# Edge-chunk sums split over two partition halves: paired TensorE products, a two-half accumulator, a doubled first weight, and window starts loaded straight from the per-row table

A Trainium2 kernel in raw Bass, reviewed for correctness before it was run.

## The reference

~~~python
import numpy as np
import jax
import jax.numpy as jnp
def _softmax(x, axis=-1):
    return jax.nn.softmax(x, axis=axis)
def _gelu(x):
    return jax.nn.gelu(x, approximate=True)
def _silu(x):
    return jax.nn.silu(x)
def _sigmoid(x):
    return jax.nn.sigmoid(x)
def _layernorm(x, axis=-1, eps=1e-05):
    m = jnp.mean(x, axis=axis, keepdims=True)
    v = jnp.var(x, axis=axis, keepdims=True)
    return (x - m) / jnp.sqrt(v + eps)
def _scatter_add(tgt, idx, src, axis=0):
    return tgt.at[idx].add(src)
def _segment_sum(src, seg, n):
    return jax.ops.segment_sum(src, seg, n)
kernel_name = 'mk_gnn_resnorm_d1_gnn_r8_4a25e2'
def setup_inputs(seed: int=0):
    np.random.seed(seed)
    _w = jnp.asarray
    def _rec_inputs():
        import jax
        import jax.numpy as jnp
        _gk = jax.random.key(seed)
        x = -0.0005121 + 1.001 * jax.random.normal(jax.random.fold_in(_gk, 1), (12500, 64), jnp.float32)
        src = jax.random.randint(jax.random.fold_in(_gk, 2), (400000,), 0, 12500, jnp.int32)
        dst = jnp.minimum((12500 * jax.random.uniform(jax.random.fold_in(_gk, 3), (400000,)) ** 2.0).astype(jnp.int32), 99999)
        _o = jnp.argsort(dst, stable=True)
        src = src[_o]
        dst = dst[_o]
        edge_attr_64 = -8.16379e-05 + 0.999858 * jax.random.normal(jax.random.fold_in(_gk, 12), (400000, 64), jnp.float32)
        return (x, src, dst, edge_attr_64)
    x, src, dst, edge_attr_64 = _rec_inputs()
    def _L0_gnn_setup():
        import jax, jax.numpy as jnp
        import numpy as np
        N_NODES = 6250
        N_EDGES = 200000
        HID = 64
        key = jax.random.key(seed)
        ks = jax.random.split(key, 8)
        node_feat = jax.random.normal(ks[0], (N_NODES, HID), dtype=jnp.float32)
        edge_feat = jax.random.normal(ks[1], (N_EDGES, HID), dtype=jnp.float32)
        src = jax.random.randint(ks[2], (N_EDGES,), 0, N_NODES, dtype=jnp.int32)
        dst = jax.random.randint(ks[3], (N_EDGES,), 0, N_NODES, dtype=jnp.int32)
        s1 = 1.0 / np.sqrt(HID)
        s2 = 1.0 / np.sqrt(2 * HID)
        W1 = jax.random.uniform(ks[4], (HID, 2 * HID), jnp.float32, -s1, s1)
        b1 = jax.random.uniform(ks[5], (2 * HID,), jnp.float32, -s1, s1)
        W2 = jax.random.uniform(ks[6], (2 * HID, HID), jnp.float32, -s2, s2)
        b2 = jax.random.uniform(ks[7], (HID,), jnp.float32, -s2, s2)
        return {'node_feat': node_feat, 'edge_feat': edge_feat, 'src': src, 'dst': dst, 'W1': W1, 'b1': b1, 'W2': W2, 'b2': b2}
    _L0_gnn_all = _L0_gnn_setup()
    _L0_gnn_in = {k: v for k, v in _L0_gnn_all.items() if k in ('W1', 'b1', 'W2', 'b2')}
    del _L0_gnn_all
    return {'x': x, 'src': src, 'dst': dst, 'edge_attr_64': edge_attr_64, 'L0_gnn_W1': _L0_gnn_in['W1'], 'L0_gnn_b1': _L0_gnn_in['b1'], 'L0_gnn_W2': _L0_gnn_in['W2'], 'L0_gnn_b2': _L0_gnn_in['b2']}
def reference(x, src, dst, edge_attr_64, L0_gnn_W1, L0_gnn_b1, L0_gnn_W2, L0_gnn_b2):
    import jax
    import jax.numpy as jnp
    def _L0_gnn_ref(node_feat, edge_feat, src, dst, W1, b1, W2, b2):
        import jax, jax.numpy as jnp
        import numpy as np
        N_NODES = 6250
        N_EDGES = 200000
        HID = 64
        msg = node_feat[src] + edge_feat
        agg = jax.ops.segment_sum(msg, dst, num_segments=node_feat.shape[0])
        h = jax.nn.relu(agg @ W1 + b1)
        return h @ W2 + b2
    x = _layernorm(x + _L0_gnn_ref(x, edge_attr_64, src, dst, L0_gnn_W1, L0_gnn_b1, L0_gnn_W2, L0_gnn_b2), axis=-1)
    return x
_drawn_inputs = setup_inputs
def setup_inputs(seed=0):
    import zlib
    import numpy as np
    out = dict(_drawn_inputs(seed))
    spreads = {}
    factors = {'L0_gnn_b1': 3.143}
    for name, (base, spread) in spreads.items():
        noise = np.random.default_rng([zlib.crc32(name.encode()), seed]).standard_normal(out[name].shape)
        drawn = base * np.exp(spread * noise) if base else spread * noise
        out[name] = jnp.asarray(drawn.astype(out[name].dtype))
    for name, factor in factors.items():
        out[name] = (out[name] * factor).astype(out[name].dtype)
    return out
~~~

## The kernel before

This version passed the check below.

Parts that the change does not touch are left out, as marked.

~~~python
import math
import numpy as np
from collections import namedtuple
from contextlib import ExitStack
import concourse.bass as bass
from concourse import mybir
P = 128
LN_EPS = 1e-5
PARTS = 3
TOP = 256
CROWS = 84
FINE = 16
RARE = 1e-7
Unit = namedtuple("Unit", "first width nodes block row passes")
Slot = namedtuple("Slot", "group col n width key_cols pieces")
Piece = namedtuple("Piece", "unit at cols opens closes")
def rare_above(mean, cap):
    if mean >= cap:
        return False
    term, total, k = math.exp(-mean + (cap + 1) * math.log(mean) - math.lgamma(cap + 2)), 0.0, cap + 1
    while term > 1e-30:
        total, k = total + term, k + 1
        term *= mean / k
    return total <= RARE
def plan(n_nodes, n_edges, counted, hi):
# ... lines 26 to 76 left out
    return units, slots, windows, ranges
def within(value, top):
    return value if isinstance(value, int) else value.with_bounds(min_val=0, max_val=top)
def timeline(units, slots, groups, gathered, counted):
    cost = [x.n * (195 + 92 * x.width) + 500 for x in slots]
    S, total = len(slots), sum(cost)
    FIRST, LAST = 90.0, 36.0 + 6.8 * gathered + 1.4 * groups
    begin, run = [], 0
    for c in cost:
        begin.append(FIRST + (LAST - FIRST) * run / total)
        run += c
    chunk = (LAST - 36.0) / gathered
    gathers_at = [[] for _ in range(S + 1)]
# ... lines 90 to 105 left out
def build(nc, x, src, dst, edge_attr, w1, b1, w2, b2, out):
    f32, i32, i16, bf16 = mybir.dt.float32, mybir.dt.int32, mybir.dt.int16, mybir.dt.bfloat16
    f16 = mybir.dt.float16
    ALU, ACT, AX = mybir.AluOpType, mybir.ActivationFunctionType, mybir.AxisListType
    N, D = x.shape
    E = src.shape[0]
    HID = w1.shape[1]
    TILES = 5
    CHUNK = P * TILES
    NCH = E // CHUNK
    ROWS = NCH // TILES
    ROW = TILES * CHUNK
    RT = TILES * TILES
    CCH = CROWS * TILES
    GCH = NCH - CCH
    COUNTED = CCH * CHUNK
    assert NCH * CHUNK == E and ROWS * TILES == NCH and ROWS <= P
    SHIFT = 6
    WIN = 1 << SHIFT
    NWIN = -(-N // WIN)
    width_of = lambda kind, i: WIN
    HI = -(-N // P)
    LOG_P = P.bit_length() - 1
    FH = 8
    FN = FH * P
    FB = N // FN
    FREST = HI - FB * FH
    LAST = N - (HI - 1) * P
    AGG = max(HI * P, N + WIN)
    assert FB % 2 == 0 and FREST == 2 and FREST * P <= 512
    FINES = ROW // FINE
    CFINE = CROWS * FINES
    UNITS, SLOTS, WINDOWS, RANGES = plan(N, E, COUNTED, HI)
    NU, NS, GROUPS = len(UNITS), len(SLOTS), len(RANGES)
    BLOCKS = UNITS[-1].block + 1
    assert UNITS[-1].first + UNITS[-1].nodes <= N and BLOCKS >= 4 and GROUPS <= P
    SPAN = max(b - a for a, b in RANGES)
    REC = 3 * FINE
    RUN = P // FINE
    PAD = max(0, max(RANGES[r // P][1] + RUN * j + RUN for r, (_, _, j) in enumerate(WINDOWS)) - CFINE)
    assert PAD <= 5 * P
    DENSE = [u for u, x in enumerate(UNITS) if max(x.passes) * P > TOP]
    LIST = GROUPS * P
    BLOCK_UNITS = [[u for u, x in enumerate(UNITS) if x.block == b] for b in range(BLOCKS)]
    BLOCK_ROWS = [sum(UNITS[u].nodes for u in us) for us in BLOCK_UNITS]
    BLOCK_NODE = [UNITS[us[0]].first for us in BLOCK_UNITS]
    UNIT_END = {p.unit: s for s, x in enumerate(SLOTS) for p in x.pieces if p.closes}
    BLOCK_END = [UNIT_END[us[-1]] for us in BLOCK_UNITS]
    PIECES = [(s, k) for s, x in enumerate(SLOTS) for k in range(len(x.pieces))]
    SLOT_PIECES = [sum(len(x.pieces) for x in SLOTS[:s + 1]) for s in range(NS)]
    UNIT_PIECES = {SLOTS[s].pieces[k].unit: n + 1 for n, (s, k) in enumerate(PIECES)}
    BANKS = 3
    GROUP_FIRST = [next(s for s, x in enumerate(SLOTS) if x.group == g) for g in range(GROUPS)]
    GROUP_LAST = [max(s for s, x in enumerate(SLOTS) if x.group == g) for g in range(GROUPS)]
    GATHERS_AT, JOBS_AT = timeline(UNITS, SLOTS, GROUPS, GCH, CCH)
    PLACE = {(kind, i): place for jobs in JOBS_AT for place, kind, i in jobs}
    at_slots = lambda pairs: {s: [g for t, g in pairs if t == s] for s in {t for t, _ in pairs}}
    EARLY_GROUPS = 2
    later = range(EARLY_GROUPS, GROUPS)
    SEARCH_LOAD = at_slots([(max(0, GROUP_FIRST[g] - 18), g) for g in later])
    SEARCH = at_slots([(max(0, GROUP_FIRST[g] - 11), g) for g in later])
    SUBTRACT = at_slots([(max(0, GROUP_FIRST[g] - 5), g) for g in later])
    TURN_TABLE = at_slots([(max(0, GROUP_FIRST[g] - 6), g) for g in later])
    MULTIPLY, TURN_SUMS, ADD_SUMS = {}, {}, {}
# ... lines 170 to 175 left out
        while to < NS and any(t in TURN_TABLE for t in range(to, to + 4)):
            to += 1
        TURN_SUMS.setdefault(to, []).append(b)
        ADD_SUMS.setdefault(min(to + 3, NS), []).append(b)
    XC = PARTS * D + 1
    LAG = 2
    AT_REGS = 16
    OSLOTS = 4
    RING = 3
    TABLES = 3
    GSLOTS, XSLOTS, CSLOTS = 8, 5, 6
    edge_v = edge_attr.rearrange("(c p j) f -> c p (j f)", p=P, j=TILES)
    src_v = src.rearrange("(t e) -> t e", t=ROWS)
# ... lines 189 to 192 left out
    record_dram = nc.dram_tensor("edge_records", (CFINE + PAD, REC), i16, kind="Internal").ap()
    most_dram = nc.dram_tensor("fine_most", (CFINE,), i16, kind="Internal").ap()
    chunk_dram = nc.dram_tensor("chunk_rows", (2, NCH), i32, kind="Internal").ap()
    with ExitStack() as ctx:
        def sb(name, shape, dt=f32):
            return ctx.enter_context(nc.sbuf_tensor(name, shape, dt))
        def sem(name):
            return ctx.enter_context(nc.semaphore(name))
        ident = sb("ident", [P, P])
        ident_h = sb("ident_h", [P, P], f16)
        iota_row = sb("iota_row", [P, WIN])
        iota_key = sb("iota_key", [P, 4 * HI], f16)
        iota_lo = sb("iota_lo", [P, P], f16)
        ones_b = sb("ones_b", [P, P], bf16)
        zeros_b = sb("zeros_b", [D, 1], bf16)
        lists = sb("lists", [P, AGG])
        agg = lists[0:D, :]
        counts = [sb(f"counts{k}", [P, HI * P], bf16) for k in range(2)]
        x_parts = sb("x_parts", [P, HI * XC], bf16)
        degrees = sb("degrees", [P, BLOCKS])
        over = sb("over", [P, len(DENSE)])
        rel_t = sb("rel_t", [P, NCH * TILES], i16)
        idx_t = sb("idx_t", [P, GCH * TILES], i32)
# ... lines 216 to 233 left out
        sums = sb("sums", [P, XC])
        most = sb("most", [ROWS, FINES], i16)
        least = sb("least", [ROWS, TILES])
        chunk_most = sb("chunk_most", [ROWS, TILES])
        span_i = sb("span_i", [ROWS, TILES], i32)
        chunk_out = sb("chunk_out", [ROWS, 2, TILES], i32)
        w1_sb = sb("w1_sb", [D, HID])
        w2_sb = sb("w2_sb", [HID, D])
        b1_sb = sb("b1_sb", [HID, 1])
        b2_sb = sb("b2_sb", [1, D])
        b2_parts = sb("b2_parts", [1, PARTS, D], bf16)
        eps = sb("eps", [P, 1])
        less_top = sb("less_top", [P, 1])
        zero = sb("zero", [P, 1])
        ones_f = sb("ones_f", [P, 1])
        signs = sb("signs", [P, 3])
        signs_row = sb("signs_row", [1, 4])
        redo_i = sb("redo_i", [1, 1], i32)
        extra_row, least_row = (lists[96:97, k * NCH:(k + 1) * NCH].bitcast(i32) for k in range(2))
        dst_i, src_i, rel = (lists[0:ROWS, k * ROW:(k + 1) * ROW] for k in range(3))
        dst_i, src_i = dst_i.bitcast(i32), src_i.bitcast(i32)
        stage = x_parts[0:ROWS, 0:HI * PARTS * D].bitcast(f32)
        src_f, hi_i = stage[:, 0:ROW], stage[:, ROW:2 * ROW].bitcast(i32)
        record_out = counts[0][0:CROWS, 0:FINES * REC].bitcast(f32).rearrange("t (b k) -> t b k", k=REC // 2)
        pad_out = onehot[0][:, 0:5 * REC // 2]
# ... lines 259 to 262 left out
        XH = HI // 2
# ... lines 264 to 275 left out
        counted_ps = ctx.enter_context(nc.psum_tensor("counted_ps", [P, 2048], f32))
# ... lines 277 to 281 left out
        chunk_ps = [ctx.enter_context(nc.psum_tensor(f"chunk_ps{k}", [P, 512], f32)) for k in range(2)]
        sums_ps = ctx.enter_context(nc.psum_tensor("sums_ps", [P, 512], f32))
        turn_ps = ctx.enter_context(nc.psum_tensor("turn_ps", [P, 512], f32))
# ... lines 285 to 324 left out
        TURNED = {"idx": (in_chunk(src_f), [count_ps[0][:, 0:512], count_ps[0][:, 512:1024]], 4),
                  "rel": (in_chunk(rel), [count_ps[1][:, 0:512], count_ps[1][:, 512:1024]], 4)}
        def turns(name):
            _, banks, per = TURNED[name]
            for g, k in enumerate(range(0, RT, per)):
                n = min(per, RT - k)
                yield k, n, banks[g % 2][:, 0:n * ROWS].rearrange("p (k t) -> p k t", k=n)
        NTURNS = {name: len(list(turns(name))) for name in TURNED}
        ADDED = {}
        for s in range(NS + 1):
            for place, _, _ in JOBS_AT[s]:
                if place >= LAG:
                    ADDED["chunk", place - LAG] = len(ADDED) + 1
            if s == NS:
                for place in range(NCH - LAG, NCH):
                    ADDED["chunk", place] = len(ADDED) + 1
            for b in ADD_SUMS.get(s, []):
                ADDED["block", b] = len(ADDED) + 1
        ALL_ADDED = len(ADDED)
        assert ALL_ADDED == NCH + BLOCKS
        LISTS = 0
        runs_of = []
        for r, (b, w, j) in enumerate(WINDOWS):
            if j == 0:
                t = 1
                while r + t < len(WINDOWS) and WINDOWS[r + t][2] == t:
                    t += 1
# ... lines 352 to 355 left out
        NLISTS = 2 * len(runs_of) + 2
        CONSTS = 9
        @block.sync
        def _(sp):
# ... lines 360 to 367 left out
            def load_most(g):
# ... lines 369 to 371 left out
                sp.dma_start(most_b[g % 2][:, 0:b - a],
                             most_dram[a:b].rearrange("(o n) -> o n", o=1).broadcast_to([P, b - a])).then_inc(most_in[g % 2], 16)
            for k in range(4):
                load_gathered(k)
            sp.wait_ge(lists_made, NLISTS)
            for k, of in enumerate((node_list, run_list)):
                sp.dma_start(list_i[k], of.rearrange("o (g p) -> o g p", g=GROUPS)).then_inc(lists_moved, 16)
            sp.wait_ge(consts_made, 1)
            sp.dma_start(record_dram[CFINE:CFINE + PAD, :].rearrange("(a b) k -> a (b k)", b=1),
                         pad_out[0:PAD, 0:REC // 2].bitcast(i16)).then_inc(records_out, 16)
            for k in range(4, GSLOTS):
                load_gathered(k)
            sp.dma_start(w1_sb[:, :], w1).then_inc(weights_in, 16)
            sp.dma_start(w2_sb[:, :], w2).then_inc(weights_in, 16)
            sp.dma_start(b1_sb[:, :], b1.rearrange("(h o) -> h o", o=1)).then_inc(weights_in, 16)
            sp.dma_start(b2_sb[:, :], b2.rearrange("(o f) -> o f", o=1)).then_inc(weights_in, 16)
            for i in range(CSLOTS):
                load_counted(i)
            sp.wait_ge(most_made, 1)
            sp.dma_start(most_dram.rearrange("(t k) -> t k", t=CROWS), most[0:CROWS, :]).then_inc(most_out, 16)
            sp.wait_ge(records_made, 2)
            sp.dma_start(record_dram[0:CFINE, :].rearrange("(t b) k -> t (b k)", t=CROWS),
                         counts[0][0:CROWS, 0:FINES * REC].bitcast(i16)).then_inc(records_out, 16)
            sp.wait_ge(most_out, 16)
            for g in range(EARLY_GROUPS):
                load_most(g)
            sp.wait_ge(lists_moved, 32)
            sp.dma_start(x_all[:, 0:(HI - 1) * D].rearrange("p (h f) -> p h f", f=D), x_v).then_inc(x_in, 16)
            sp.wait_ge(x_pad, 1)
            sp.dma_start(x_all[0:LAST, (HI - 1) * D:], x[(HI - 1) * P:, :]).then_inc(x_in, 16)
            sp.wait_ge(chunk_made, 2)
            sp.dma_start(chunk_dram.rearrange("k (t s) -> t k s", t=ROWS), chunk_out[:, :, :]).then_inc(chunk_out_done, 16)
            sp.wait_ge(chunk_out_done, 16)
            sp.wait_ge(taken["rel"], NTURNS["rel"])
            for k, row in enumerate((extra_row, least_row)):
                sp.dma_start(row, chunk_dram[k:k + 1, :]).then_inc(chunk_rows_in, 16)
            for s in range(NS + 1):
                for g in SEARCH_LOAD.get(s, []):
                    load_most(g)
                for place, kind, i in JOBS_AT[s]:
                    after = i + (GSLOTS if kind == "gather" else CSLOTS)
                    if after < (GCH if kind == "gather" else CCH):
                        sp.wait_ge(summed, place + 1)
                        if kind == "gather":
                            load_gathered(after)
                        else:
                            load_counted(after)
            sp.wait_ge(redo_known, 1)
            redo = sp.value_load(redo_i[0:1, 0:1], min_val=0, max_val=1)
            with sp.If(0 < redo):
                with sp.Fori(1, NCH + 1) as after:
                    c = (after - 1).with_bounds(min_val=0, max_val=NCH - 1)
                    sp.wait_ge(redo_done, after)
                    sp.dma_start(gmsg[:, 0:TILES * D], edge_v[c]).then_inc(redo_in, 16)
                    sp.dma_start(idx_redo[:, :], src_c[c]).then_inc(redo_in, 16)
            def load_x(b, k):
                sp.dma_start(x_res[k], x_v[:, bass.ds(within(b * FH, (FB - 1) * FH), FH), :]).then_inc(x_res_in[k], 16)
            sp.wait_ge(hid_summed, 1)
            load_x(0, 0)
            load_x(1, 1)
            def store(b, k):
                sp.wait_ge(out_ready, b + 1)
                sp.dma_start(out_v[:, bass.ds(within(b * FH, (FB - 1) * FH), FH), :], outb[k]).then_inc(stored[k], 16)
            with sp.Fori(0, FB - 2, 2) as b:
                for k in range(2):
# ... lines 437 to 531 left out
        def _(act):
            act.wait_ge(src_in, 16)
            nc.scalar.copy(src_f, src_i).then_inc(src_copied, 1)
            def part(h, k):
                if k == 0:
                    act.wait_ge(x_in, 32)
                else:
                    act.wait_ge(rest[h], k)
                nc.scalar.copy(x_part(h, k),
                               x_half[h].rearrange("p (h f) -> p h f", h=XH)).then_inc(parted[h][k], 1)
            for g, (k, n, ps) in enumerate(turns("idx")):
                act.wait_ge(turned["idx"], g + 1)
                nc.scalar.copy(idx_t[:, :].rearrange("p (t k) -> p k t", k=RT)[:, k:k + n, :],
                               ps[:, :, CROWS:ROWS]).then_inc(taken["idx"], 1)
            act.wait_ge(taken["rel"], NTURNS["rel"])
            act.wait_ge(records_made, 2)
            act.wait_ge(consts_made, CONSTS)
            nc.scalar.copy(agg[:, :], zeros_b[:, 0:1].broadcast_to([D, AGG])).then_inc(agg_zeroed, 1)
            def copy_tables(g):
                act.wait_ge(tables_turned, g + 1)
                if g >= TABLES:
                    act.wait_ge(slot_made, GROUP_LAST[g - TABLES] + 1)
                nc.scalar.activation(tables[g % TABLES][:, :, :], turn_ps[:, 0:2 * P].unsqueeze(2).broadcast_to([P, 2 * P, 2]),
                                     ACT.Relu, bias=zero[:, 0:1]).then_inc(tables_copied, 1)
            for g in range(EARLY_GROUPS):
                copy_tables(g)
            for h in range(2):
                part(h, 0)
            nc.scalar.copy(x_cols[:, :, PARTS * D], ones_b[:, 0:HI]).then_inc(x_ones, 1)
            act.wait_ge(weights_in, 64)
            nc.scalar.copy(b2_parts[:, 0, :], b2_sb[:, :]).then_inc(b2_parted, 1)
            def keep_unit(u):
                unit = UNITS[u]
                act.wait_ge(piece_used, UNIT_PIECES[u])
                if u == BLOCK_UNITS[unit.block][0]:
                    if unit.block == 0:
                        act.wait_ge(records_out, 32)
                    elif unit.block == 1:
                        for h in range(2):
                            act.wait_ge(parted[h][PARTS - 1], 1)
                    else:
                        act.wait_ge(block_summed, unit.block - 1)
                ps = unit_ps[u % BANKS][:, 0:unit.nodes * HI]
                to = counts[unit.block % 2][:, :].rearrange("p (h r) -> p h r", r=P)[:, :, unit.row:unit.row + unit.nodes]
                nc.scalar.copy(to, ps.rearrange("p (n h) -> p h n", h=HI)).then_inc(unit_kept, 1)
                if u in DENSE:
                    act.wait_ge(unit_kept, u + 1)
# ... lines 579 to 590 left out
            for s in range(NS + 1):
# ... lines 592 to 596 left out
                if s in (4, 8):
                    k = s // 4
                    for h in range(2):
                        part(h, k)
                    act.wait_ge(b2_rest, k)
                    nc.scalar.copy(b2_parts[:, k, :], b2_sb[:, :]).then_inc(b2_parted, 1)
                for b, _, upto in MULTIPLY.get(s, []):
                    if upto == HI:
                        copy_sums(b)
            act.wait_ge(weights_in, 64)
            def relu(b, k, n=FH, first=False):
                act.wait_ge(hid_summed, b + 1)
                if not first:
                    act.wait_ge(y_summed, b - 1)
                nc.scalar.activation(hid[k][:, 0:n * P], count_ps[k][:, 0:n * P], ACT.Relu,
                                     bias=b1_sb[:, 0:1]).then_inc(hid_ready, 1)
            def square(b, k, n=FH):
                act.wait_ge(cen_ready, b + 1)
                nc.scalar.activation(sq[k][:, 0:n, :], cen[k][:, 0:n, :], ACT.Square).then_inc(sq_ready, 1)
            def root(b, k, n=FH):
                act.wait_ge(var_ready, b + 1)
                nc.scalar.activation(std[k][:, 0:n], var[k][:, 0:n], ACT.Sqrt, bias=eps[:, 0:1],
                                     scale=1.0 / D).then_inc(std_ready, 1)
# ... lines 620 to 634 left out
        def _(dve):
# ... lines 636 to 681 left out
            def subtract(g):
# ... lines 683 to 688 left out
                nc.vector.tensor_scalar(keys[g % 2][:, :].rearrange("p (b e) -> p b e", e=FINE), of, node_key[:, g:g + 1],
                                        float(8 * HI), ALU.subtract, ALU.min).then_inc(keys_ready, 1)
            for g in range(EARLY_GROUPS):
                search(g)
            for g, (k, n, ps) in enumerate(turns("rel")):
                dve.wait_ge(turned["rel"], g + 1)
                nc.vector.tensor_copy(rel_t[:, :].rearrange("p (t k) -> p k t", k=RT)[:, k:k + n, :],
                                      ps).then_inc(taken["rel"], 1)
            for g in range(EARLY_GROUPS):
                subtract(g)
            dve.wait_ge(taken["rel"], NTURNS["rel"])
            dve.wait_ge(agg_zeroed, 1)
            dve.wait_ge(consts_made, CONSTS)
            dve.wait_ge(chunk_rows_in, 32)
            nc.vector.tensor_copy(key_pairs, iota_key[:, :].bitcast(f32)).then_inc(iotas_set, 1)
            nc.vector.tensor_copy(lo_pairs, iota_lo[:, :].bitcast(f32)).then_inc(iotas_set, 1)
            nc.vector.tensor_copy(node_ps, iota_row[:, :]).then_inc(iotas_set, 1)
            dve.wait_ge(iotas_set, 3)
            def mix(k):
                s, t = k % GSLOTS, k % XSLOTS
                dve.wait_ge(gin[s], 16 * (k // GSLOTS + 1))
                dve.wait_ge(gathered[t], 16 * TILES * (k // XSLOTS + 1))
                to = gmsg[:, s * TILES * D:(s + 1) * TILES * D]
                nc.vector.tensor_tensor(to, to, xmsg[:, t * TILES * D:(t + 1) * TILES * D], ALU.add).then_inc(mixed, 1)
            def mark(place, kind, i):
                c = i if kind == "count" else CCH + i
                if place >= OSLOTS:
                    dve.wait_ge(summed, place - OSLOTS + 1)
                nc.vector.tensor_tensor(
                    onehot[place % OSLOTS][:, :].rearrange("p (j n) -> p j n", j=TILES),
                    node_ps.unsqueeze(1).broadcast_to([P, TILES, WIN]),
                    rel_t[:, c * TILES:(c + 1) * TILES].unsqueeze(2).broadcast_to([P, TILES, WIN]),
                    ALU.is_equal).then_inc(marked, 1)
            JOB = {place: (kind, i) for jobs in JOBS_AT for place, kind, i in jobs}
            at_regs = {kind: [dve.alloc_register(f"at_{kind}{k}") for k in range(AT_REGS)] for kind in ("gather", "count")}
            def add(place):
                kind, i = JOB[place]
                if i % AT_REGS == 0:
                    c, upto = (i, CCH) if kind == "count" else (CCH + i, NCH)
                    n = min(AT_REGS, upto - c)
                    dve.load(at_regs[kind][0:n], least_row[:, c:c + n])
                at = dve.snap(at_regs[kind][i % AT_REGS], min_val=0, max_val=N - 1)
                number = ADDED["chunk", place]
                dve.wait_ge(summed, min(place | 1, NCH - 1) + 1)
                if number > 1:
                    dve.wait_ge(added, number - 1)
                w = width_of(kind, i)
                to = agg[:, bass.ds(at, w)]
                nc.vector.tensor_tensor(to, to, chunk_ps[place // 2 % 2][0:D, place % 2 * WIN:place % 2 * WIN + w], ALU.add).then_inc(added, 1)
            def add_sums(b):
                number, n, first = ADDED["block", b], BLOCK_ROWS[b], BLOCK_NODE[b]
                dve.wait_ge(sums_turned, b + 1)
                dve.wait_ge(added, number - 1)
                to = agg[:, first:first + n]
                nc.vector.tensor_tensor(to, to, turn_ps[0:D, 256:256 + n], ALU.add).then_inc(added, 1)
            def make_slot(s):
                slot = SLOTS[s]
                n, w = slot.n, slot.key_cols
                dve.wait_ge(tables_copied, slot.group + 1)
                if s >= RING:
# ... lines 749 to 787 left out
            dve.wait_ge(unit_kept, NU)
            dve.wait_ge(unit_checked, len(DENSE))
            dve.wait_ge(sums_copied, BLOCKS)
            dve.wait_ge(signs_made, 2)
            nc.vector.tensor_reduce(signs[:, 0:1], degrees[:, :], axis=AX.X, op=ALU.add).then_inc(signs_made, 1)
            nc.vector.tensor_reduce(signs[:, 1:2], over[:, :], axis=AX.X, op=ALU.max).then_inc(signs_made, 1)
            nc.vector.tensor_reduce(signs[96:97, 2:3], extra_row, axis=AX.X, op=ALU.max).then_inc(signs_made, 1)
            dve.wait_ge(signs_summed, 1)
            nc.vector.tensor_scalar(signs_row[:, 0:1], sums_ps[0:1, 256:257], float(COUNTED), None,
                                    ALU.not_equal).then_inc(redo_step, 1)
            nc.vector.tensor_reduce(signs_row[:, 1:2], sums_ps[0:1, 257:259], axis=AX.X, op=ALU.add).then_inc(redo_step, 1)
            dve.wait_ge(redo_step, 2)
            nc.vector.tensor_tensor(signs_row[:, 2:3], signs_row[:, 0:1], signs_row[:, 1:2], ALU.add).then_inc(redo_step, 1)
            dve.wait_ge(redo_step, 3)
            nc.vector.tensor_scalar(redo_i[:, :], signs_row[:, 2:3], 1.0, None, ALU.min).then_inc(redo_known, 1)
            dve.wait_ge(redo_known, 1)
            redo = dve.value_load(redo_i[0:1, 0:1], min_val=0, max_val=1)
            more = dve.alloc_register("extra_windows")
            extra_regs, least_regs = [dve.alloc_register("extra")], [dve.alloc_register("least")]
            with dve.If(0 < redo):
                dve.wait_ge(added, ALL_ADDED)
                nc.vector.memset(agg[:, :], 0.0).then_inc(redo_done, 1)
                dve.wait_ge(redo_done, 1)
                dve.wait_ge(redo_iota, 1)
                dve.reg_mov(more, 1)
                with dve.Fori(0, NCH) as c:
                    dve.load(extra_regs, extra_row[:, bass.ds(c, 1)])
                    dve.load(least_regs, least_row[:, bass.ds(c, 1)])
                    extra = dve.snap(extra_regs[0], min_val=0, max_val=NWIN - 1)
                    first_at = dve.snap(least_regs[0], min_val=0, max_val=N - 1)
                    with dve.Fori(0, extra + 1) as w:
                        due = dve.snap(more, min_val=1, max_val=NCH * NWIN)
                        nc.vector.scalar_tensor_tensor(
                            out=onehot[0][:, :].rearrange("p (j n) -> p j n", j=TILES),
                            in0=iota_row[:, :].unsqueeze(1).broadcast_to([P, TILES, WIN]),
                            scalar=win_start[:, bass.ds(w.with_bounds(min_val=0, max_val=NWIN - 1), 1)],
                            in1=rel_t[:, bass.ds(c * TILES, TILES)].unsqueeze(2).broadcast_to([P, TILES, WIN]),
                            op0=ALU.add, op1=ALU.is_equal).then_inc(redo_marked, 1)
                        dve.wait_ge(redo_summed, due)
                        to = agg[:, bass.ds((first_at + w * WIN).with_bounds(min_val=0, max_val=N - 1), WIN)]
                        nc.vector.tensor_tensor(to, to, chunk_ps[0][0:D, 0:WIN], ALU.add).then_inc(redo_added, 1)
                        dve.wait_ge(redo_added, due)
                        dve.reg_add(more, more, 1)
                    nc.vector.memset(signs_row[:, 3:4], 0.0).then_inc(redo_done, 1)
            def center(b, k, n=FH):
                dve.wait_ge(y_summed, b + 1)
                dve.wait_ge(x_res_in[k], b * 8 + (16 - 8 * k) if n == FH else b * 8 + 32)
                y = chunk_ps[k][:, 0:n * D].rearrange("p (h f) -> p h f", h=n)
                nc.vector.tensor_tensor(res[k][:, 0:n, :], y, x_res[k][:, 0:n, :], ALU.add).then_inc(res_ready, 1)
                dve.wait_ge(res_ready, b + 1)
                nc.vector.tensor_reduce(tot[k][:, 0:n], res[k][:, 0:n, :], axis=AX.X, op=ALU.add).then_inc(tot_ready, 1)
                dve.wait_ge(tot_ready, b + 1)
                nc.vector.scalar_tensor_tensor(
                    out=cen[k][:, 0:n, :], in0=tot[k][:, 0:n].unsqueeze(2).broadcast_to([P, n, D]),
                    scalar=-1.0 / D, in1=res[k][:, 0:n, :], op0=ALU.mult, op1=ALU.add).then_inc(cen_ready, 1)
            def variance(b, k, n=FH):
                dve.wait_ge(sq_ready, b + 1)
# ... lines 845 to 866 left out
        def _(pe):
# ... lines 868 to 886 left out
            def turn_table(g, added_sums=0):
# ... lines 888 to 891 left out
                if added_sums:
                    pe.wait_ge(added, added_sums)
                nc.tensor.transpose(turn_ps[:, 0:P], keys[g % 2][:, :], ident[:, :])
                nc.tensor.matmul(turn_ps[:, P:2 * P], lows[g % 2][:, :], ident_h[:, :], start=True, stop=True).then_inc(tables_turned, 1)
            for g in range(EARLY_GROUPS):
                turn_table(g)
            pe.wait_ge(taken["rel"], NTURNS["rel"])
            pe.wait_ge(taken["idx"], NTURNS["idx"])
            def product(place, kind, i):
                if kind == "count":
                    s = i % CSLOTS
                    rows_at = cmsg[:, s * TILES * D:(s + 1) * TILES * D]
                    pe.wait_ge(cin[s], 16 * (i // CSLOTS + 1))
                else:
                    s = i % GSLOTS
                    rows_at = gmsg[:, s * TILES * D:(s + 1) * TILES * D]
                    pe.wait_ge(mixed, i + 1)
                if place >= 4:
                    pe.wait_ge(added, ADDED["chunk", place // 2 * 2 - 3])
                pe.wait_ge(marked, place + 1)
                w = width_of(kind, i)
                for j in range(TILES):
                    mm = nc.tensor.matmul(chunk_ps[place // 2 % 2][0:D, place % 2 * WIN:place % 2 * WIN + w], rows_at[:, j * D:(j + 1) * D],
                                          onehot[place % OSLOTS][:, j * w:(j + 1) * w], start=(j == 0),
                                          stop=(j == TILES - 1))
                mm.then_inc(summed, 1)
            def count_slot(s):
                slot = SLOTS[s]
                pe.wait_ge(slot_made, s + 1)
                for piece in slot.pieces:
                    u = piece.unit
                    if piece.opens and u >= BANKS:
# ... lines 924 to 933 left out
            def multiply(b, h0, h1):
# ... lines 935 to 945 left out
                if h1 == HI:
                    mm.then_inc(block_summed, 1)
            def turn_sums(b, tables_due):
                n = BLOCK_ROWS[b]
                pe.wait_ge(sums_copied, b + 1)
                pe.wait_ge(tables_copied, tables_due)
                if b:
                    pe.wait_ge(added, ADDED["block", b - 1])
                for k in range(PARTS):
                    mm = nc.tensor.matmul(turn_ps[0:D, 256:256 + n], sums[0:n, k * D:(k + 1) * D], ident[0:n, 0:n],
                                          start=(k == 0), stop=(k == PARTS - 1))
                mm.then_inc(sums_turned, 1)
            tables_due, last_turned = EARLY_GROUPS, None
            for s in range(NS + 1):
                for job in JOBS_AT[s]:
                    product(*job)
                late = {b for b, _, _ in MULTIPLY.get(s, [])}
                for b in TURN_SUMS.get(s, []):
                    if b not in late:
                        turn_sums(b, tables_due)
                        last_turned = b
                for g in TURN_TABLE.get(s, []):
# ... lines 968 to 970 left out
                    count_slot(s)
                for b, h0, h1 in MULTIPLY.get(s, []):
                    multiply(b, h0, h1)
                for b in TURN_SUMS.get(s, []):
                    if b in late:
                        turn_sums(b, tables_due)
            pe.wait_ge(weights_in, 64)
            pe.wait_ge(added, ALL_ADDED)
            pe.wait_ge(unit_kept, NU)
            pe.wait_ge(signs_made, 5)
            nc.tensor.matmul(sums_ps[0:1, 256:259], ones_f[:, :], signs[:, :], start=True, stop=True).then_inc(signs_summed, 1)
            pe.wait_ge(redo_known, 1)
            redo = pe.value_load(redo_i[0:1, 0:1], min_val=0, max_val=1)
            more = pe.alloc_register("extra_windows_pe")
            extra_reg = [pe.alloc_register("extra_pe")]
            with pe.If(0 < redo):
                pe.reg_mov(more, 1)
                with pe.Fori(0, NCH) as c:
                    pe.wait_ge(redo_gathered, c * (16 * TILES) + 16 * TILES)
                    pe.load(extra_reg, extra_row[:, bass.ds(c, 1)])
                    extra = pe.snap(extra_reg[0], min_val=0, max_val=NWIN - 1)
                    with pe.Fori(0, extra + 1) as w:
                        pe.wait_ge(redo_marked, pe.snap(more, min_val=1, max_val=NCH * NWIN))
                        for j in range(TILES):
                            mm = nc.tensor.matmul(chunk_ps[0][0:D, 0:WIN], gmsg[:, j * D:(j + 1) * D],
                                                  onehot[0][:, j * WIN:(j + 1) * WIN], start=(j == 0), stop=(j == TILES - 1))
                        mm.then_inc(redo_summed, 1)
                        pe.reg_add(more, more, 1)
                pe.wait_ge(redo_done, NCH + 1)
                nc.tensor.matmul(sums_ps[:, 0:1], ones_b[:, :], ones_b[:, 0:1], start=True, stop=True)
            def hidden(b, k, n=FH, first=False):
                if not first:
                    pe.wait_ge(hid_ready, b - 1)
                for o in range(0, n * P, 512):
                    m = min(512, n * P - o)
                    mm = nc.tensor.matmul(count_ps[k][:, o:o + m], w1_sb[:, :], agg[:, bass.ds(within(b * FN + o, AGG - m), m)],
                                          start=True, stop=True)
                mm.then_inc(hid_summed, 1)
            def project(b, k, n=FH, first=False):
                pe.wait_ge(hid_ready, b + 1)
                if not first:
                    pe.wait_ge(res_ready, b - 1)
# ... lines 1013 to 1016 left out
                for i in range(n):
                    mm = nc.tensor.matmul(chunk_ps[k][:, i * D:(i + 1) * D], hid[k][:, i * P:(i + 1) * P], w2_sb[:, :],
                                          start=False, stop=(i == n - 1), skip_group_check=True)
                mm.then_inc(y_summed, 1)
            hidden(0, 0, first=True)
            hidden(1, 1, first=True)
# ... lines 1023 to 1034 left out
INPUTS = ["x", "src", "dst", "edge_attr_64", "L0_gnn_W1", "L0_gnn_b1", "L0_gnn_W2", "L0_gnn_b2"]
def kernel(**inputs):
# ... lines 1037 to 1040 left out
    for name in INPUTS:
        a = np.ascontiguousarray(inputs[name])
        arrays[f"in_{name}"] = a
        args.append(nc.dram_tensor(f"in_{name}", a.shape, mybir.dt.from_np(a.dtype), kind="ExternalInput").ap())
    shape = inputs["x"].shape
    args.append(nc.dram_tensor("out_nodes", shape, mybir.dt.float32, kind="ExternalOutput").ap())
# ... lines 1047 to 1050 left out
~~~

## The change

Two neighbouring chunks now share one PSUM bank by partition half, so their 64-column matmuls can run side by side in the array. Each half is added into its own half of `lists`, so consecutive VectorE adds no longer wait for each other. The first layer contracts over all 128 partitions against two stacked copies of W1, which sums the halves for free. Window starts come directly from `chunk_out`, so the loads from DRAM into a row move into the rarely taken redo branch.

~~~diff
--- before.py
+++ after.py
@@ -79,9 +79,9 @@
     return value if isinstance(value, int) else value.with_bounds(min_val=0, max_val=top)
 def timeline(units, slots, groups, gathered, counted):
     cost = [x.n * (195 + 92 * x.width) + 500 for x in slots]
     S, total = len(slots), sum(cost)
-    FIRST, LAST = 90.0, 36.0 + 6.8 * gathered + 1.4 * groups
+    FIRST, LAST = 90.0, 36.0 + 6.6 * gathered + 1.4 * groups
     begin, run = [], 0
     for c in cost:
         begin.append(FIRST + (LAST - FIRST) * run / total)
         run += c
@@ -178,9 +178,8 @@
         TURN_SUMS.setdefault(to, []).append(b)
         ADD_SUMS.setdefault(min(to + 3, NS), []).append(b)
     XC = PARTS * D + 1
     LAG = 2
-    AT_REGS = 16
     OSLOTS = 4
     RING = 3
     TABLES = 3
     GSLOTS, XSLOTS, CSLOTS = 8, 5, 6
@@ -203,11 +202,11 @@
         iota_row = sb("iota_row", [P, WIN])
         iota_key = sb("iota_key", [P, 4 * HI], f16)
         iota_lo = sb("iota_lo", [P, P], f16)
         ones_b = sb("ones_b", [P, P], bf16)
-        zeros_b = sb("zeros_b", [D, 1], bf16)
+        zeros_b = sb("zeros_b", [P, 1], bf16)
         lists = sb("lists", [P, AGG])
-        agg = lists[0:D, :]
+        halves = [lists[k * D:(k + 1) * D, :] for k in range(2)]
         counts = [sb(f"counts{k}", [P, HI * P], bf16) for k in range(2)]
         x_parts = sb("x_parts", [P, HI * XC], bf16)
         degrees = sb("degrees", [P, BLOCKS])
         over = sb("over", [P, len(DENSE)])
@@ -236,9 +235,9 @@
         least = sb("least", [ROWS, TILES])
         chunk_most = sb("chunk_most", [ROWS, TILES])
         span_i = sb("span_i", [ROWS, TILES], i32)
         chunk_out = sb("chunk_out", [ROWS, 2, TILES], i32)
-        w1_sb = sb("w1_sb", [D, HID])
+        w1_sb = sb("w1_sb", [P, HID])
         w2_sb = sb("w2_sb", [HID, D])
         b1_sb = sb("b1_sb", [HID, 1])
         b2_sb = sb("b2_sb", [1, D])
         b2_parts = sb("b2_parts", [1, PARTS, D], bf16)
@@ -248,9 +247,9 @@
         ones_f = sb("ones_f", [P, 1])
         signs = sb("signs", [P, 3])
         signs_row = sb("signs_row", [1, 4])
         redo_i = sb("redo_i", [1, 1], i32)
-        extra_row, least_row = (lists[96:97, k * NCH:(k + 1) * NCH].bitcast(i32) for k in range(2))
+        extra_row, least_row = (counts[0][0:1, 2 * k * NCH:2 * (k + 1) * NCH].bitcast(i32) for k in range(2))
         dst_i, src_i, rel = (lists[0:ROWS, k * ROW:(k + 1) * ROW] for k in range(3))
         dst_i, src_i = dst_i.bitcast(i32), src_i.bitcast(i32)
         stage = x_parts[0:ROWS, 0:HI * PARTS * D].bitcast(f32)
         src_f, hi_i = stage[:, 0:ROW], stage[:, ROW:2 * ROW].bitcast(i32)
@@ -330,8 +329,9 @@
                 n = min(per, RT - k)
                 yield k, n, banks[g % 2][:, 0:n * ROWS].rearrange("p (k t) -> p k t", k=n)
         NTURNS = {name: len(list(turns(name))) for name in TURNED}
         ADDED = {}
+        half_of = lambda key: key[1] % 2 if key[0] == "chunk" else 0
         for s in range(NS + 1):
             for place, _, _ in JOBS_AT[s]:
                 if place >= LAG:
                     ADDED["chunk", place - LAG] = len(ADDED) + 1
@@ -341,8 +341,11 @@
             for b in ADD_SUMS.get(s, []):
                 ADDED["block", b] = len(ADDED) + 1
         ALL_ADDED = len(ADDED)
         assert ALL_ADDED == NCH + BLOCKS
+        ADDED_BEFORE, latest = {}, [0, 0]
+        for key, number in ADDED.items():
+            ADDED_BEFORE[key], latest[half_of(key)] = latest[half_of(key)], number
         LISTS = 0
         runs_of = []
         for r, (b, w, j) in enumerate(WINDOWS):
             if j == 0:
@@ -380,9 +383,10 @@
             sp.dma_start(record_dram[CFINE:CFINE + PAD, :].rearrange("(a b) k -> a (b k)", b=1),
                          pad_out[0:PAD, 0:REC // 2].bitcast(i16)).then_inc(records_out, 16)
             for k in range(4, GSLOTS):
                 load_gathered(k)
-            sp.dma_start(w1_sb[:, :], w1).then_inc(weights_in, 16)
+            for half in range(2):
+                sp.dma_start(w1_sb[half * D:(half + 1) * D, :], w1).then_inc(weights_in, 16)
             sp.dma_start(w2_sb[:, :], w2).then_inc(weights_in, 16)
             sp.dma_start(b1_sb[:, :], b1.rearrange("(h o) -> h o", o=1)).then_inc(weights_in, 16)
             sp.dma_start(b2_sb[:, :], b2.rearrange("(o f) -> o f", o=1)).then_inc(weights_in, 16)
             for i in range(CSLOTS):
@@ -400,12 +404,8 @@
             sp.wait_ge(x_pad, 1)
             sp.dma_start(x_all[0:LAST, (HI - 1) * D:], x[(HI - 1) * P:, :]).then_inc(x_in, 16)
             sp.wait_ge(chunk_made, 2)
             sp.dma_start(chunk_dram.rearrange("k (t s) -> t k s", t=ROWS), chunk_out[:, :, :]).then_inc(chunk_out_done, 16)
-            sp.wait_ge(chunk_out_done, 16)
-            sp.wait_ge(taken["rel"], NTURNS["rel"])
-            for k, row in enumerate((extra_row, least_row)):
-                sp.dma_start(row, chunk_dram[k:k + 1, :]).then_inc(chunk_rows_in, 16)
             for s in range(NS + 1):
                 for g in SEARCH_LOAD.get(s, []):
                     load_most(g)
                 for place, kind, i in JOBS_AT[s]:
@@ -418,8 +418,11 @@
                             load_counted(after)
             sp.wait_ge(redo_known, 1)
             redo = sp.value_load(redo_i[0:1, 0:1], min_val=0, max_val=1)
             with sp.If(0 < redo):
+                sp.wait_ge(chunk_out_done, 16)
+                for k, row in enumerate((extra_row, least_row)):
+                    sp.dma_start(row, chunk_dram[k:k + 1, :]).then_inc(chunk_rows_in, 16)
                 with sp.Fori(1, NCH + 1) as after:
                     c = (after - 1).with_bounds(min_val=0, max_val=NCH - 1)
                     sp.wait_ge(redo_done, after)
                     sp.dma_start(gmsg[:, 0:TILES * D], edge_v[c]).then_inc(redo_in, 16)
@@ -545,9 +548,9 @@
                                ps[:, :, CROWS:ROWS]).then_inc(taken["idx"], 1)
             act.wait_ge(taken["rel"], NTURNS["rel"])
             act.wait_ge(records_made, 2)
             act.wait_ge(consts_made, CONSTS)
-            nc.scalar.copy(agg[:, :], zeros_b[:, 0:1].broadcast_to([D, AGG])).then_inc(agg_zeroed, 1)
+            nc.scalar.copy(lists[:, :], zeros_b[:, 0:1].broadcast_to([P, AGG])).then_inc(agg_zeroed, 1)
             def copy_tables(g):
                 act.wait_ge(tables_turned, g + 1)
                 if g >= TABLES:
                     act.wait_ge(slot_made, GROUP_LAST[g - TABLES] + 1)
@@ -557,9 +560,9 @@
                 copy_tables(g)
             for h in range(2):
                 part(h, 0)
             nc.scalar.copy(x_cols[:, :, PARTS * D], ones_b[:, 0:HI]).then_inc(x_ones, 1)
-            act.wait_ge(weights_in, 64)
+            act.wait_ge(weights_in, 80)
             nc.scalar.copy(b2_parts[:, 0, :], b2_sb[:, :]).then_inc(b2_parted, 1)
             def keep_unit(u):
                 unit = UNITS[u]
                 act.wait_ge(piece_used, UNIT_PIECES[u])
@@ -602,9 +605,9 @@
                     nc.scalar.copy(b2_parts[:, k, :], b2_sb[:, :]).then_inc(b2_parted, 1)
                 for b, _, upto in MULTIPLY.get(s, []):
                     if upto == HI:
                         copy_sums(b)
-            act.wait_ge(weights_in, 64)
+            act.wait_ge(weights_in, 80)
             def relu(b, k, n=FH, first=False):
                 act.wait_ge(hid_summed, b + 1)
                 if not first:
                     act.wait_ge(y_summed, b - 1)
@@ -698,9 +701,9 @@
                 subtract(g)
             dve.wait_ge(taken["rel"], NTURNS["rel"])
             dve.wait_ge(agg_zeroed, 1)
             dve.wait_ge(consts_made, CONSTS)
-            dve.wait_ge(chunk_rows_in, 32)
+            dve.wait_ge(chunk_made, 2)
             nc.vector.tensor_copy(key_pairs, iota_key[:, :].bitcast(f32)).then_inc(iotas_set, 1)
             nc.vector.tensor_copy(lo_pairs, iota_lo[:, :].bitcast(f32)).then_inc(iotas_set, 1)
             nc.vector.tensor_copy(node_ps, iota_row[:, :]).then_inc(iotas_set, 1)
             dve.wait_ge(iotas_set, 3)
@@ -719,28 +722,29 @@
                     node_ps.unsqueeze(1).broadcast_to([P, TILES, WIN]),
                     rel_t[:, c * TILES:(c + 1) * TILES].unsqueeze(2).broadcast_to([P, TILES, WIN]),
                     ALU.is_equal).then_inc(marked, 1)
             JOB = {place: (kind, i) for jobs in JOBS_AT for place, kind, i in jobs}
-            at_regs = {kind: [dve.alloc_register(f"at_{kind}{k}") for k in range(AT_REGS)] for kind in ("gather", "count")}
+            at_regs = {kind: [dve.alloc_register(f"at_{kind}{k}") for k in range(TILES)] for kind in ("gather", "count")}
             def add(place):
                 kind, i = JOB[place]
-                if i % AT_REGS == 0:
-                    c, upto = (i, CCH) if kind == "count" else (CCH + i, NCH)
-                    n = min(AT_REGS, upto - c)
-                    dve.load(at_regs[kind][0:n], least_row[:, c:c + n])
-                at = dve.snap(at_regs[kind][i % AT_REGS], min_val=0, max_val=N - 1)
-                number = ADDED["chunk", place]
+                if i % TILES == 0:
+                    row = (i if kind == "count" else CCH + i) // TILES
+                    dve.load(at_regs[kind], chunk_out[row:row + 1, 1, :])
+                at = dve.snap(at_regs[kind][i % TILES], min_val=0, max_val=N - 1)
+                before = ADDED_BEFORE["chunk", place]
                 dve.wait_ge(summed, min(place | 1, NCH - 1) + 1)
-                if number > 1:
-                    dve.wait_ge(added, number - 1)
+                if before:
+                    dve.wait_ge(added, before)
                 w = width_of(kind, i)
-                to = agg[:, bass.ds(at, w)]
-                nc.vector.tensor_tensor(to, to, chunk_ps[place // 2 % 2][0:D, place % 2 * WIN:place % 2 * WIN + w], ALU.add).then_inc(added, 1)
+                to = halves[place % 2][:, bass.ds(at, w)]
+                nc.vector.tensor_tensor(to, to, chunk_ps[place // 2 % 2][place % 2 * D:(place % 2 + 1) * D, 0:w],
+                                        ALU.add).then_inc(added, 1)
             def add_sums(b):
-                number, n, first = ADDED["block", b], BLOCK_ROWS[b], BLOCK_NODE[b]
+                n, first = BLOCK_ROWS[b], BLOCK_NODE[b]
                 dve.wait_ge(sums_turned, b + 1)
-                dve.wait_ge(added, number - 1)
-                to = agg[:, first:first + n]
+                if ADDED_BEFORE["block", b]:
+                    dve.wait_ge(added, ADDED_BEFORE["block", b])
+                to = halves[0][:, first:first + n]
                 nc.vector.tensor_tensor(to, to, turn_ps[0:D, 256:256 + n], ALU.add).then_inc(added, 1)
             def make_slot(s):
                 slot = SLOTS[s]
                 n, w = slot.n, slot.key_cols
@@ -790,9 +794,9 @@
             dve.wait_ge(sums_copied, BLOCKS)
             dve.wait_ge(signs_made, 2)
             nc.vector.tensor_reduce(signs[:, 0:1], degrees[:, :], axis=AX.X, op=ALU.add).then_inc(signs_made, 1)
             nc.vector.tensor_reduce(signs[:, 1:2], over[:, :], axis=AX.X, op=ALU.max).then_inc(signs_made, 1)
-            nc.vector.tensor_reduce(signs[96:97, 2:3], extra_row, axis=AX.X, op=ALU.max).then_inc(signs_made, 1)
+            nc.vector.tensor_reduce(signs[0:ROWS, 2:3], chunk_out[:, 0, :], axis=AX.X, op=ALU.max).then_inc(signs_made, 1)
             dve.wait_ge(signs_summed, 1)
             nc.vector.tensor_scalar(signs_row[:, 0:1], sums_ps[0:1, 256:257], float(COUNTED), None,
                                     ALU.not_equal).then_inc(redo_step, 1)
             nc.vector.tensor_reduce(signs_row[:, 1:2], sums_ps[0:1, 257:259], axis=AX.X, op=ALU.add).then_inc(redo_step, 1)
@@ -805,10 +809,11 @@
             more = dve.alloc_register("extra_windows")
             extra_regs, least_regs = [dve.alloc_register("extra")], [dve.alloc_register("least")]
             with dve.If(0 < redo):
                 dve.wait_ge(added, ALL_ADDED)
-                nc.vector.memset(agg[:, :], 0.0).then_inc(redo_done, 1)
+                nc.vector.memset(lists[:, :], 0.0).then_inc(redo_done, 1)
                 dve.wait_ge(redo_done, 1)
+                dve.wait_ge(chunk_rows_in, 32)
                 dve.wait_ge(redo_iota, 1)
                 dve.reg_mov(more, 1)
                 with dve.Fori(0, NCH) as c:
                     dve.load(extra_regs, extra_row[:, bass.ds(c, 1)])
@@ -823,9 +828,9 @@
                             scalar=win_start[:, bass.ds(w.with_bounds(min_val=0, max_val=NWIN - 1), 1)],
                             in1=rel_t[:, bass.ds(c * TILES, TILES)].unsqueeze(2).broadcast_to([P, TILES, WIN]),
                             op0=ALU.add, op1=ALU.is_equal).then_inc(redo_marked, 1)
                         dve.wait_ge(redo_summed, due)
-                        to = agg[:, bass.ds((first_at + w * WIN).with_bounds(min_val=0, max_val=N - 1), WIN)]
+                        to = halves[0][:, bass.ds((first_at + w * WIN).with_bounds(min_val=0, max_val=N - 1), WIN)]
                         nc.vector.tensor_tensor(to, to, chunk_ps[0][0:D, 0:WIN], ALU.add).then_inc(redo_added, 1)
                         dve.wait_ge(redo_added, due)
                         dve.reg_add(more, more, 1)
                     nc.vector.memset(signs_row[:, 3:4], 0.0).then_inc(redo_done, 1)
@@ -896,26 +901,30 @@
             for g in range(EARLY_GROUPS):
                 turn_table(g)
             pe.wait_ge(taken["rel"], NTURNS["rel"])
             pe.wait_ge(taken["idx"], NTURNS["idx"])
-            def product(place, kind, i):
+            def rows_of(place, kind, i):
                 if kind == "count":
                     s = i % CSLOTS
-                    rows_at = cmsg[:, s * TILES * D:(s + 1) * TILES * D]
                     pe.wait_ge(cin[s], 16 * (i // CSLOTS + 1))
-                else:
-                    s = i % GSLOTS
-                    rows_at = gmsg[:, s * TILES * D:(s + 1) * TILES * D]
-                    pe.wait_ge(mixed, i + 1)
-                if place >= 4:
-                    pe.wait_ge(added, ADDED["chunk", place // 2 * 2 - 3])
-                pe.wait_ge(marked, place + 1)
-                w = width_of(kind, i)
+                    return cmsg[:, s * TILES * D:(s + 1) * TILES * D]
+                s = i % GSLOTS
+                pe.wait_ge(mixed, i + 1)
+                return gmsg[:, s * TILES * D:(s + 1) * TILES * D]
+            def products(pair):
+                first = pair[0][0]
+                if first >= 4:
+                    pe.wait_ge(added, ADDED["chunk", first - 3])
+                pe.wait_ge(marked, pair[-1][0] + 1)
+                rows = [rows_of(*job) for job in pair]
                 for j in range(TILES):
-                    mm = nc.tensor.matmul(chunk_ps[place // 2 % 2][0:D, place % 2 * WIN:place % 2 * WIN + w], rows_at[:, j * D:(j + 1) * D],
-                                          onehot[place % OSLOTS][:, j * w:(j + 1) * w], start=(j == 0),
-                                          stop=(j == TILES - 1))
-                mm.then_inc(summed, 1)
+                    for half, (place, kind, i) in enumerate(pair):
+                        w = width_of(kind, i)
+                        mm = nc.tensor.matmul(chunk_ps[place // 2 % 2][half * D:(half + 1) * D, 0:w], rows[half][:, j * D:(j + 1) * D],
+                                              onehot[place % OSLOTS][:, j * w:(j + 1) * w], start=(j == 0),
+                                              stop=(j == TILES - 1))
+                        if j == TILES - 1:
+                            mm.then_inc(summed, 1)
             def count_slot(s):
                 slot = SLOTS[s]
                 pe.wait_ge(slot_made, s + 1)
                 for piece in slot.pieces:
@@ -956,10 +965,10 @@
                                           start=(k == 0), stop=(k == PARTS - 1))
                 mm.then_inc(sums_turned, 1)
             tables_due, last_turned = EARLY_GROUPS, None
             for s in range(NS + 1):
-                for job in JOBS_AT[s]:
-                    product(*job)
+                for k in range(0, len(JOBS_AT[s]), 2):
+                    products(JOBS_AT[s][k:k + 2])
                 late = {b for b, _, _ in MULTIPLY.get(s, [])}
                 for b in TURN_SUMS.get(s, []):
                     if b not in late:
                         turn_sums(b, tables_due)
@@ -973,9 +982,9 @@
                     multiply(b, h0, h1)
                 for b in TURN_SUMS.get(s, []):
                     if b in late:
                         turn_sums(b, tables_due)
-            pe.wait_ge(weights_in, 64)
+            pe.wait_ge(weights_in, 80)
             pe.wait_ge(added, ALL_ADDED)
             pe.wait_ge(unit_kept, NU)
             pe.wait_ge(signs_made, 5)
             nc.tensor.matmul(sums_ps[0:1, 256:259], ones_f[:, :], signs[:, :], start=True, stop=True).then_inc(signs_summed, 1)
@@ -984,8 +993,9 @@
             more = pe.alloc_register("extra_windows_pe")
             extra_reg = [pe.alloc_register("extra_pe")]
             with pe.If(0 < redo):
                 pe.reg_mov(more, 1)
+                pe.wait_ge(chunk_rows_in, 32)
                 with pe.Fori(0, NCH) as c:
                     pe.wait_ge(redo_gathered, c * (16 * TILES) + 16 * TILES)
                     pe.load(extra_reg, extra_row[:, bass.ds(c, 1)])
                     extra = pe.snap(extra_reg[0], min_val=0, max_val=NWIN - 1)
@@ -1002,9 +1012,9 @@
                 if not first:
                     pe.wait_ge(hid_ready, b - 1)
                 for o in range(0, n * P, 512):
                     m = min(512, n * P - o)
-                    mm = nc.tensor.matmul(count_ps[k][:, o:o + m], w1_sb[:, :], agg[:, bass.ds(within(b * FN + o, AGG - m), m)],
+                    mm = nc.tensor.matmul(count_ps[k][:, o:o + m], w1_sb[:, :], lists[:, bass.ds(within(b * FN + o, AGG - m), m)],
                                           start=True, stop=True)
                 mm.then_inc(hid_summed, 1)
             def project(b, k, n=FH, first=False):
                 pe.wait_ge(hid_ready, b + 1)
~~~

## The check

The check is the build for the chip, then a run in the instruction-level simulator with its race detector on. The run must end, and the outputs must be finite and agree with the reference within bounds. The ways it can end:

A. it passes
B. a data race: two accesses to the same memory (SBUF, PSUM or DRAM) that nothing orders, a PSUM bank conflict among them
C. a semaphore race: a wait that different increments can meet, or an increment or clear that is not ordered with a wait and can change what the wait sees
D. deadlock or hang: instructions wait on each other for ever, whether the build finds the cycle, the simulator stops, or the run times out
E. NaN or inf turns up in an output or on the way
F. wrong values: finite, but they differ from the reference by more than the check allows
G. a read of memory that was never written or still holds another tile's data, or an access out of bounds
H. the build refuses the kernel: no space, an operand or instruction that the hardware rules do not allow, or a check of the builder such as low-precision accumulation
I. the chip stops the program with an error

## The review, before the run

Sizes: NCH = 625, CCH = 420, GCH = 205, ROWS = 125, AGG = max(12544, 12564) = 12564.

**Accumulator aliasing.** `lists` first holds dst, src and rel on partitions 0–124, columns 0–9599. ScalarE now zeroes all 128 partitions. It first waits for every `taken["rel"]`, `records_made` 2 and the constants, and it has itself taken every idx turn. The visible views of dst, src and rel cover all 125 rows, so the waits that protected rows 0–63 also protect rows 64–124. The old rows at partition 96 have moved to `counts[0]`. VectorE waits for `agg_zeroed` before any add. `zeros_b` grew to P rows; its memset is not shown, but a full slice covers them.

**PSUM banks.** Pair q writes `chunk_ps[q % 2]`, partitions 0–63 and 64–127, columns 0–63.
- The two accumulation groups are open together in one bank. The Trainium skill's PSUM page says groups in different 32-partition quadrants are independent, because `first_mm` clears only the bank × quadrants written. Here those are quadrants 0–1 and 2–3.
- The add of place 2q or 2q+1 waits for `summed` ≥ 2q+2, after both groups' last matmuls. The last place, 624, waits for 625.
- Reuse of the bank by pair q+2 waits for the add of place `first - 3`, the odd member of pair q. No bank is read while it is written.

**Order of adds.** `ADDED_BEFORE` takes the previous number in the same half, with block sums in half 0. The tuple assignment reads the old `latest` first. All `added` increments come from VectorE in program order, as `marked` already did. `ALL_ADDED` still gates the first layer.

**Deadlock.** `products` needs marks 2q and 2q+1 before either product. Between those marks VectorE may run the add of 2q−2, which needs `summed` 2q, the preceding pair. Mark 2q+1 needs `summed` 2q−2. Neither depends on pair q. Loads run 8 or 6 chunks ahead of their slot, so waiting for both operands first closes no cycle.

**Pair alignment: the least trusted place.** PE picks the partition half by `enumerate(pair)`, while VectorE picks it by `place % 2`. They agree only if every `JOBS_AT[s]` but the last non-empty one has even length. That part of `timeline` is not shown. An odd step would make VectorE read the wrong half. The old parity arithmetic (`place // 2`, `place | 1`) and the step-of-two loop suggest jobs are issued in pairs, and the odd 625th chunk lands alone in half 0.

**Window starts.** The DRAM view "k (t s) -> t k s" makes chunk c equal to `chunk_out[c // 5, 1, c % 5]`. 420 is a multiple of 5, so gathered chunks also begin on a row. VectorE waits for `chunk_made` 2. Loads of 13 registers existed before, so 5 is no new form. A load from an arbitrary partition is new, but this is a register load rather than a lane operand. The largest end is 12499 + 64 = 12563, inside AGG.

**Weights.** There are five DMAs, so 80; all three visible waits were raised. Both halves of `w1_sb` are loaded and all of `lists` is initialised, so the K = 128 product reads nothing unwritten.

**Redo flag.** The reduce of `chunk_out[:, 0, :]` writes rows 0–124 of column 2. The old code needed that column cleared elsewhere, and `signs_made` still totals 5. A sum of non-negative extras clipped to 1 has the same meaning. With sorted dst a chunk spans about 40 nodes at most on average, below 64, so redo should not run.

**Redo branch.** `counts[0]` is free by then, because `sums_copied` BLOCKS precedes `redo_known`. VectorE and PE both wait for `chunk_rows_in` 32. VectorE clears both halves and uses only half 0.

**Dropped wait.** VectorE no longer waits for `chunk_rows_in`, but `taken["rel"]` and `agg_zeroed` (after the idx turns) still protect the turn banks before the iotas are written.

**Operands and numerics.** The add takes one SBUF and one PSUM input, both starting at partition 0 or both at 64, which is legal. Splitting the fp32 sum only changes rounding.

Chances: A 0.75, B 0.05, C 0.02, D 0.03, E 0.01, F 0.05, G 0.03, H 0.05, I 0.01.

Forecast: A

## The result

The version failed with a semaphore race.

~~~text
SemaphoreRace: The program ends on core 0 but no engine of the core is ordered after these semaphore increments. Wait for each on core 0 before the program ends (a plain Pool drain also waits for Pool's own DMAs):
  semaphore $123 chunk_out_done: SP (I-90) (incremented it to 16)
~~~

## The repair

A later version passed the same check. Against the failing version:

~~~diff
--- before.py
+++ after.py
@@ -412,20 +412,20 @@
                     after = i + (GSLOTS if kind == "gather" else CSLOTS)
                     if after < (GCH if kind == "gather" else CCH):
                         sp.wait_ge(summed, place + 1)
                         if kind == "gather":
                             load_gathered(after)
                         else:
                             load_counted(after)
             sp.wait_ge(redo_known, 1)
             redo = sp.value_load(redo_i[0:1, 0:1], min_val=0, max_val=1)
+            sp.wait_ge(chunk_out_done, 16)
             with sp.If(0 < redo):
-                sp.wait_ge(chunk_out_done, 16)
                 for k, row in enumerate((extra_row, least_row)):
                     sp.dma_start(row, chunk_dram[k:k + 1, :]).then_inc(chunk_rows_in, 16)
                 with sp.Fori(1, NCH + 1) as after:
                     c = (after - 1).with_bounds(min_val=0, max_val=NCH - 1)
                     sp.wait_ge(redo_done, after)
                     sp.dma_start(gmsg[:, 0:TILES * D], edge_v[c]).then_inc(redo_in, 16)
                     sp.dma_start(idx_redo[:, :], src_c[c]).then_inc(redo_in, 16)
             def load_x(b, k):
                 sp.dma_start(x_res[k], x_v[:, bass.ds(within(b * FH, (FB - 1) * FH), FH), :]).then_inc(x_res_in[k], 16)
~~~

## Why

**The fault.** SP issues this DMA on every run:

`sp.dma_start(chunk_dram.rearrange("k (t s) -> t k s", t=ROWS), chunk_out[:, :, :]).then_inc(chunk_out_done, 16)`

Before the change, an unconditional `sp.wait_ge(chunk_out_done, 16)` stood on the next line. SP needed it because it then loaded `extra_row` and `least_row` back from `chunk_dram`.

The change took the window starts straight from `chunk_out`, so only the redo branch still needs the two rows. The loads were moved under `with sp.If(0 < redo):`, and the wait moved with them. The DMA and its increment stayed outside.

The counts per path are then:
- redo = 1: one increment of 16 and one wait for 16.
- redo = 0: one increment of 16 and no wait.

On the second path SP skips the only visible wait. When the program ends, no engine is ordered after that increment. The message says this: `chunk_out_done: SP (I-90) (incremented it to 16)`, with `no engine of the core is ordered after these semaphore increments`.

SP waits for many later events, but none of them follows from this DMA. VectorE reads `chunk_out` itself after `chunk_made`, not `chunk_dram`. Later DMAs of the same queue did not help here either, as the message shows.

**The sibling semaphore.** `chunk_rows_in` moved in the same edit, but as a whole. Its two increments, SP's `then_inc(chunk_rows_in, 16)`, sit inside the branch. So do its waits for 32 on VectorE and PE. With redo = 0 nothing increments it, so nothing is left over, and the message does not name it.

**The repair.** It moves one line. `sp.wait_ge(chunk_out_done, 16)` now stands after `value_load` and before `sp.If`, so SP meets it on both paths. The increment is ordered before SP's end whatever redo is, and in the branch the wait still precedes the loads from `chunk_dram`. This cures the ordering rather than silencing the check. The wait comes after `redo_known`, long after the DMA was issued, so it should cost little; no timing is shown.

Everything else in the change stayed as it was and the later version passed. The two halves, the paired products, the five weight loads, the window starts from `chunk_out` and the dropped `taken["rel"]` wait on SP therefore have nothing to do with the failure.

**Not settled.** The value of redo in the failing run is not printed. That it was 0 is inferred from the message together with the repair. Whether the checker would accept a run of the failing version with redo = 1 is not run. The redo branch itself may not have been exercised by the passing run.

## On a chip

Harm is unlikely in this run by the code: on the redo = 0 path nothing in the code shown reads `chunk_dram`, and the DMA is issued long before the program ends. What is missing is a guarantee that its increment has landed by then. The Trainium skill's DMA page wants a semaphore to be 0 at its first DMA use, so a late increment could in principle disturb a following run, but nothing shown demonstrates that.

## The review in hindsight

The review never follows `chunk_out_done`. Under "Redo branch" it checks that "VectorE and PE both wait for `chunk_rows_in` 32". Under "Dropped wait" it looks only at what VectorE lost by no longer waiting for `chunk_rows_in`. Both steps ask whether each reader still has its wait. Neither asks whether each increment still has a waiter on every path.

The decisive fact was already in the review: "so redo should not run". Put beside the SP part of the diff, it shows `wait_ge(chunk_out_done, 16)` removed from straight-line code and added inside `sp.If(0 < redo)`, while the `then_inc(chunk_out_done, 16)` just above it is an unchanged context line. Counting by path gives 16 incremented and nothing waited for when redo = 0.

The review did count the weight semaphore (five DMAs, 80). The same count on this one, done once per side of the branch, would have shown it. Instead the most doubt went to pair alignment, which the passing repair shows to be sound for this input, and C received 0.02.

## What to carry to other kernels

When a wait moves into a conditional branch, look for the DMA increments it covered and count both sides of the branch: on every path some engine must be ordered after a DMA's increment that stays outside, most plainly by a wait that every path meets (for Pool's own DMAs a plain Pool drain also serves). Moving producer, increment and wait together, as was done with `chunk_rows_in`, leaves no increment over on the path that skips the branch, provided every engine's branch tests the same value. A DMA whose data is no longer read on the common path still needs some engine to be ordered after its increment before the program ends; here later DMAs on the same queue did not stand in for the wait.
